# A change to a kernel

A Trainium2 kernel in raw Bass. Each change is traced through the code before it is run; then its result is given, and at the end why.

## The inputs

From the reference program:

~~~python
kernel_name = 'mk_metaformer_d2_conv_nchw1024_r4_6d2b71'
~~~

The reference program's inputs, by name, type and shape:

~~~text
x: float32 [16, 256, 16, 16]
L0_conv_conv_w: float32 [8, 8]
L0_conv_conv_b: float32 [8]
L0_conv_gn_w: float32 [8]
L0_conv_gn_b: float32 [8]
L0_ffn_gate_w: float32 [8, 256]
L0_ffn_w1: float32 [8, 512, 256]
L0_ffn_w2: float32 [8, 256, 512]
L0_ffn_w3: float32 [8, 512, 256]
L1_conv_weight: float32 [256, 256]
L1_conv_bias: float32 [256, 1]
L1_ffn_gate_w: float32 [256, 8]
L1_ffn_gate_b: float32 [8]
L1_ffn_w1: float32 [8, 256, 1024]
L1_ffn_b1: float32 [8, 1024]
L1_ffn_w2: float32 [8, 1024, 256]
L1_ffn_b2: float32 [8, 256]
~~~

## The kernel

This version passes the check below. Parts that the changes do not touch are left out, as marked.

~~~python
from contextlib import ExitStack
import concourse.bass as bass
from concourse import mybir
ALU = mybir.AluOpType
ACT = mybir.ActivationFunctionType
AX = mybir.AxisListType
F32 = mybir.dt.float32
F16 = mybir.dt.float16
I32 = mybir.dt.int32
U32 = mybir.dt.uint32
P = 128
NB, C, HW = 16, 256, 16
L = HW * HW
KC = C // P
HB = NB // 2
UT = L // P
NT = NB * UT
CG = 8
NG = P // CG
E = 8
FH = (512, 1024)
TILE = 256
TILES = (2 * NB * L + E * TILE) // TILE
XSCALE = 1024.0
BIG = 2.0 ** 14
def bass_metaformer(nc, x, conv_w, conv_b, gn_w, gn_b, gate0, w1, w2, w3, weight, bias,
                    gate1, gate1_b, v1, b1, v2, b2, out):
    ctx = ExitStack()
    with ctx:
        def sb(name, shape, dt=F32):
            return ctx.enter_context(nc.sbuf_tensor(name, shape, dt))
        def sem(name):
            return ctx.enter_context(nc.semaphore(name))
        def sem2(name):
            return [sem(f"{name}_{j}") for j in range(2)]
        sorted_x = nc.dram_tensor("sorted_x", ((TILES + 1) * TILE, 2 * C), F16, kind="Internal").ap()
        sorted_y = nc.dram_tensor("sorted_y", (TILES * TILE, C), F32, kind="Internal").ap()
        bank = [ctx.enter_context(nc.psum_tensor(f"bank{n}", [P, 512], F32)) for n in range(8)]
# ... lines 39 to 42 left out
        tok = sb("tok", [P, NT, C])
        region = sb("region", [P, 8192])
        wreg = sb("wreg", [P, 32768])
# ... lines 46 to 54 left out
        x_cols = region[:, 4608:5120].bitcast(F16).rearrange("p (k s n) -> p k s n", k=KC, s=2)
        y_rows = region[:, 5120:5632].rearrange("p (g c) -> p g c", g=2)
        stage1 = region[:, :].rearrange("p (j m n) -> p j m n", j=2, m=2)
        g = wreg[:, 0:8192].rearrange("p (k n) -> p k n", k=KC)
        gated = wreg[:, 8192:24576].rearrange("p (r k n) -> p r k n", r=2, k=KC)
        w1_s = wreg[:, 0:8192].bitcast(F16).rearrange("p (e k s n) -> p e k s n", e=E, k=KC, s=2)
        w3_s = wreg[:, 8192:16384].bitcast(F16).rearrange("p (e k s n) -> p e k s n", e=E, k=KC, s=2)
        w2_s = wreg[:, 16384:24576].bitcast(F16).rearrange("p (e c s n) -> p e c s n", e=E, c=4, s=2)
        stage0 = wreg[:, 24576:30720].rearrange("p (j m n) -> p j m n", j=2, m=3)
        v1_s = wreg[:, 0:16384].bitcast(F16).rearrange("p (e k s n) -> p e k s n", e=E, k=KC, s=2)
        v2_s = wreg[:, 16384:32768].bitcast(F16).rearrange("p (e c s n) -> p e c s n", e=E, c=8, s=2)
        x_in = region[:, 4096:5120].rearrange("p (j k n) -> p j k n", j=2, k=KC)
        mix = region[:, 5120:6144].rearrange("p (j r k n) -> p j r k n", j=2, r=2, k=KC)
        mix_flat = region[:, 5120:6144]
        sig_mix = region[:, 6144:7168].rearrange("p (j k n) -> p j k n", j=2, k=KC)
        own = iter((region[:, a:b] for a, b in [(7168 + 64 * n, 7232 + 64 * n) for n in range(7)]))
        four = lambda v: v.rearrange("p (r k b) -> p r k b", r=2, k=KC)
        coef, a_gn, b_gn, soft, shift, ends = (four(next(own)) for _ in range(6))
        soft_in = next(own)
# ... lines 74 to 86 left out
        st = sb("st", [P, NT, 6])
# ... lines 88 to 97 left out
        bias_row, ones_row = region[0:1, 0:C], region[0:1, C:C + P]
# ... lines 99 to 107 left out
        b1_t = sb("b1_t", [P, E, 8])
        peak = sb("peak", [P, E, 3])
        peak_all = sb("peak_all", [P, E, 3])
# ... lines 111 to 123 left out
        stats = sem("stats")
# ... lines 125 to 135 left out
        def pairs(eng, body, first=0):
            body(first)
            with eng.Fori(first + 1, HB) as i:
                body(i)
        def free(eng, semaphore, count):
            if not isinstance(count, int) or count > 0:
                eng.wait_ge(semaphore, count)
        zeros = wreg[:, 30720:32768]
        ZX = (TILES + 1) * TILE * 2 * C // P
        ZY = TILES * TILE * C // P
        ZERO_DMAS = -(-ZX // 4096) + -(-ZY // 2048)
        zeroed, zero_stored = sem("zeroed"), sem("zero_stored")
        nat_loaded, nat_turned, nat_copied, bias_loaded = sem("nat_loaded"), sem("nat_turned"), sem("nat_copied"), sem("bias_loaded")
        small_psum, small_ready = sem("small_psum"), sem("small_ready")
        gates_loaded, ones_set = sem("gates_loaded"), sem("ones_set")
        two = lambda name: [sem(f"{name}{f}") for f in range(2)]
        rows_hi, rows_ready = sem2("rows_hi"), sem2("rows_ready")
        router_psum, exp_in, exp_out = two("router_psum"), two("exp_in"), two("exp_out")
        hots_ready, counts_psum, slots_ready, scattered = two("hots_ready"), two("counts_psum"), two("slots_ready"), two("scattered")
        y_used = [sem(f"y_used_{n}") for n in range(4)]
        y_gathered = [sem(f"y_gathered_{n}") for n in range(4)]
        y_half = two("y_half")
        peak_ready, peak_spread = two("peak_ready"), two("peak_spread")
        stage_loaded = [sem2(f"stage_loaded{f}") for f in range(2)]
        w_scale, w_turned, w_hi, w_lo = two("w_scale"), sem("w_turned"), two("w_hi"), two("w_lo")
        pw_step = two("pw_step")
        fac_ready = two("fac_ready")
        xr_loaded, xr_turned, xc_ready = two("xr_loaded"), two("xr_turned"), two("xc_ready")
        z_ready, silu_done, hid_ready, hi_ready, lo_ready = two("z_ready"), two("silu_done"), sem("hid_ready"), two("hi_ready"), two("lo_ready")
        y_ready, y_copied, y_free = two("y_ready"), two("y_copied"), two("y_free")
        conv_psum, conv_added = sem2("conv_psum"), sem2("conv_added")
        block = ctx.enter_context(nc.Block())
        @block.sync
        def _(sp):
            def load_images(i):
                for j in range(2):
                    free(sp, x_turned[j], i)
                    sp.dma_start(x_in[:, j], x[bass.ds(2 * i + j, 1)].rearrange("a (k p) l -> p (a k) l", p=P)
                                 ).then_inc(x_loaded[j], 16)
                if isinstance(i, int):
                    sp.dma_start(conv1_nat, weight.rearrange("(q p) i -> p q i", p=P)).then_inc(nat_loaded, 16)
                    sp.dma_start(gate0_nat, gate0).then_inc(nat_loaded, 16)
                    sp.dma_start(b1_nat, b1.rearrange("e (c n) -> (e c) n", n=P)).then_inc(nat_loaded, 16)
            pairs(sp, load_images)
            sp.dma_start(small8[:, 0:CG], conv_w.rearrange("o i -> i o"), allow_slow_non_contiguous=True).then_inc(params, 16)
            for c, v in enumerate((conv_b, gn_w, gn_b)):
                sp.dma_start(small8[:, CG + c:CG + c + 1], v.rearrange("(c a) -> c a", a=1)).then_inc(params, 16)
# ... lines 183 to 192 left out
            def load_stage0(e, j):
                for m, w in enumerate((w1, w3)):
                    sp.dma_start(stage0[:, j, m].rearrange("p (c d) -> p c d", c=4),
                                 w[bass.ds(e, 1)].rearrange("a (c p) d -> p (a c) d", p=P)).then_inc(stage_loaded[0][j], 16)
                sp.dma_start(stage0[:, j, 2].rearrange("p (c h) -> p c h", c=KC),
                             w2[bass.ds(e, 1)].rearrange("a (c p) h -> p (a c) h", p=P)).then_inc(stage_loaded[0][j], 16)
            def load_stage1(e, j):
                sp.dma_start(stage1[:, j, 0].rearrange("p (c h) -> p c h", c=KC),
                             v1[bass.ds(e, 1)].rearrange("a (c p) h -> p (a c) h", p=P)).then_inc(stage_loaded[1][j], 16)
                sp.dma_start(stage1[:, j, 1].rearrange("p (c d) -> p c d", c=8),
                             v2[bass.ds(e, 1)].rearrange("a (c p) d -> p (a c) d", p=P)).then_inc(stage_loaded[1][j], 16)
            def load_rows(tile):
                return sp.dma_start(x_rows, sorted_x[bass.ds(tile * TILE, TILE)].rearrange("(g p) c -> p g c", p=P))
            for f, load in enumerate((load_stage0, load_stage1)):
                if f == 1:
                    sp.wait_ge(y_free[0], 16 * total + 16)
                for j in range(2):
                    load(j, j)
                with sp.Fori(1, E // 2) as i:
                    for j in range(2):
                        sp.wait_ge(w_lo[f], 2 * i + j - 1)
                        load(2 * i + j, j)
                if f == 1:
                    sp.wait_ge(w_lo[1], E)
                    sp.dma_start(bias_row, bias.rearrange("c a -> a c"), allow_slow_non_contiguous=True).then_inc(bias_loaded, 16)
                sp.wait_ge(scattered[f], 16 * 2 * NT)
                total = sp.value_load(bounds[0:1, E:E + 1], min_val=E, max_val=TILES)
                if f == 0:
# ... lines 221 to 230 left out
        CONSTS = 12
        @block.gpsimd
        def _(pool):
            ones = zeros[:, 0:P]
            nc.gpsimd.memset(ones, 1.0).then_inc(consts, 1)
            nc.gpsimd.memset(ident[:], 0.0).then_inc(consts, 1)
            nc.gpsimd.memset(zeros[:, P:2 * P], 0.0).then_inc(consts, 1)
            nc.gpsimd.memset(ones16[:], 1.0).then_inc(consts, 1)
            nc.gpsimd.iota(int_e[:, 0, :], [[-1, E]], base=E, channel_multiplier=0).then_inc(consts, 1)
            pool.wait_ge(consts, 5)
            nc.gpsimd.affine_select(out=ident[:], in_=ident[:], compare_op=ALU.not_equal, fill=1.0, base=0,
                                    pattern=[[-1, P]], channel_multiplier=1).then_inc(consts, 1)
# ... lines 243 to 245 left out
            nc.gpsimd.affine_select(out=grp, in_=ones.rearrange("p (g c) -> p g c", c=CG),
                                    compare_op=ALU.is_ge, fill=0.0, base=0,
                                    pattern=[[-CG, NG], [0, CG]], channel_multiplier=1).then_inc(consts, 1)
            nc.gpsimd.tensor_copy(rank[:], int_e[:, 0, :]).then_inc(consts, 1)
            pool.wait_ge(consts, 9)
            rep8 = repeat8.rearrange("p (g c) -> p g c", c=CG)
            nc.gpsimd.affine_select(out=rep8, in_=zeros[0:CG, P:2 * P].rearrange("p (g c) -> p g c", c=CG),
                                    compare_op=ALU.not_equal, fill=1.0, base=0, pattern=[[0, NG], [1, CG]],
                                    channel_multiplier=-1).then_inc(consts, 1)
            nc.gpsimd.tensor_copy(ident16[:], ident[:]).then_inc(consts, 1)
            nc.gpsimd.affine_select(out=grp, in_=grp, compare_op=ALU.is_ge, fill=0.0, base=CG - 1,
                                    pattern=[[CG, NG], [0, CG]], channel_multiplier=-1).then_inc(consts, 1)
            pool.wait_ge(consts, CONSTS)
            nc.gpsimd.memset(zeros, 0.0).then_inc(zeroed, 1)
            def scatter(f, t, k):
                nc.gpsimd.indirect_dma_start(sorted_x, bass.IndirectOffsetOnAxis(ap=slots[:, k, t:t + 1], axis=0),
                                             rows[:, t, :], None).then_inc(scattered[f], 16)
            def gather(f, t):
                free(pool, y_used[t % 4], HB * f + t // 4)
                to = (gath0, gath1)[f][t % 4]
                for k in range(2):
                    nc.gpsimd.indirect_dma_start(to[:, k, :], None, sorted_y,
                                                 bass.IndirectOffsetOnAxis(ap=slots[:, k, t:t + 1], axis=0)
                                                 ).then_inc(y_gathered[t % 4], 16)
            for f in range(2):
                pool.wait_ge(slots_ready[f], 1)
                for j in range(2):
                    pool.wait_ge(rows_ready[j], HB * (f + 1))
                if f == 0:
                    pool.wait_ge(zero_stored, 16 * ZERO_DMAS)
                for n in range(E):
                    if f == 0:
                        pool.wait_ge(peak_ready[f], n + 1)
                        nc.gpsimd.partition_all_reduce(peak_all[:, n], peak[:, n], P, bass.bass_isa.ReduceOp.max
                                                       ).then_inc(peak_spread[f], 1)
                    for t in range(4 * n, 4 * n + 4):
                        for k in range(2):
                            scatter(f, t, k)
                total = pool.value_load(bounds[0:1, E:E + 1], min_val=E, max_val=TILES)
                if f == 0:
                    for n in range(E):
                        pool.wait_ge(peak_ready[1], n + 1)
                        nc.gpsimd.partition_all_reduce(peak_all[:, n], peak[:, n], P, bass.bass_isa.ReduceOp.max
                                                       ).then_inc(peak_spread[1], 1)
                with pool.Fori(0, total) as n:
                    pool.wait_ge(xc_ready[f], n + 2)
                    pool.wait_ge(y_free[f], 16 * (n + 2))
                for t in range(NT):
                    gather(f, t)
        @block.tensor
        def _(pe):
            def norm_turn(s, i, j):
                pe.wait_ge(xn_ready[j], HB * s + i + 1)
                free(pe, xt_ready[j], HB * s + i)
                to = turn[j][:].rearrange("p (k n) -> p k n", k=KC)
                for k in range(KC):
                    for h in range(UT):
                        last = pe.transpose(to[:, k, h * P:(h + 1) * P], xn[:, j, h, k * P:(k + 1) * P], ident[:])
                last.then_inc(xn_turned[j], 1)
            def turn_images(i):
                for j in range(2):
                    pe.wait_ge(x_loaded[j], 16 * (i + 1))
                    free(pe, x_copied[j], i)
                    to = turn[j][:].rearrange("p (h c) -> p h c", h=UT)
                    for h in range(UT):
                        for k in range(KC):
                            last = pe.transpose(to[:, h, k * P:(k + 1) * P], x_in[:, j, k, h * P:(h + 1) * P], ident[:])
                    last.then_inc(x_turned[j], 1)
# ... lines 314 to 322 left out
            pe.wait_ge(params, 16 * 4)
            pe.matmul(misc[:, 0:CG + 3], repeat8, small8[:], start=True, stop=True).then_inc(small_psum, 1)
            def turn_normed(i):
                for j in range(2):
                    norm_turn(0, i, j)
            pairs(pe, turn_normed)
            pe.wait_ge(bd_ready, 1)
            for r in range(2):
                for k in range(KC):
                    pe.wait_ge(lines_ready, 2 * (r * KC + k) + 2)
                    pe.matmul(zb[2 * r + k][:], conv_bd[:], line[:, r, k].rearrange("p b l -> p (b l)"),
                              start=True, stop=True).then_inc(gates_psum, 1)
            pe.wait_ge(logit_ready, 1)
            pe.transpose(misc[0:64, 0:P], soft_in[:], ident[:]).then_inc(logit_turned, 1)
# ... lines 337 to 339 left out
            pe.matmul(misc[:, 256:256 + KC * NB], in_group[:], shift[:, 0].rearrange("p k b -> p (k b)"),
                      start=True, stop=True).then_inc(shift_psum, 1)
            def mix_units(i):
                for j in range(2):
# ... lines 344 to 359 left out
            def router(f, i, j):
                pe.wait_ge(xt_ready[j], HB * (2 * f + 1) + i + 1)
                for h in range(UT):
                    for k in range(KC):
                        last = pe.matmul(yb[:, bass.ds((4 * i + 2 * j + h) * E, E)], xt[:, j, k, h * P:(h + 1) * P],
                                         gate_w[:, f, k], start=(k == 0), stop=(k == KC - 1))
                last.then_inc(xt_used[j], 1)
            def routing(f):
                def units(i):
                    for j in range(2):
                        norm_turn(2 * f + 1, i, j)
                    for j in range(2):
                        router(f, i, j)
                pairs(pe, units)
                pe.wait_ge(hots_ready[f], 1)
                flat_hots = hots16[:].rearrange("p t e -> p (t e)")
                pe.matmul(misc[:, 0:NT * E], before16[:], flat_hots, start=True, stop=True)
                pe.matmul(misc[:, NT * E:2 * NT * E], ones16[:], flat_hots, start=True, stop=True).then_inc(counts_psum[f], 1)
            def stage_turns(i, j):
                e = 2 * i + j
                pe.wait_ge(stage_loaded[0][j], 48 * (i + 1))
                free(pe, w_lo[0], e)
                for m in range(2):
# ... lines 383 to 394 left out
            def turn_rows(f, tile):
                pe.wait_ge(xr_loaded[f], 16 * (tile + 1))
                for k in range(KC):
                    for s_ in range(2):
                        for r in range(2):
                            last = pe.transpose(x_turn16[:, k, s_, r * P:(r + 1) * P],
                                                x_rows[:, r, s_ * C + k * P:s_ * C + (k + 1) * P], ident16[:])
                last.then_inc(xr_turned[f], 1)
            PARTS = ((0, 0), (0, 1), (1, 0))
            def up(f, e, h):
                ws = ((w1_s, zb[2 * (h % 2)]), (w3_s, zb[2 * (h % 2) + 1])) if f == 0 else ((v1_s, zb[h]),)
                for w, z in ws:
                    for c in (2 * h, 2 * h + 1):
                        to = z[:, (c % 2) * TILE:(c % 2 + 1) * TILE]
                        for k in range(KC):
                            for ws_, xs_ in PARTS:
                                last = pe.matmul(to, w[:, e, k, ws_, c * P:(c + 1) * P], x_cols[:, k, xs_, :],
                                                 start=(k == 0 and ws_ + xs_ == 0), stop=(k == KC - 1 and ws_ == 1))
                last.then_inc(z_ready[f], 1)
# ... lines 414 to 426 left out
            def experts(f):
                halves = FH[f] // (2 * P)
                pe.wait_ge(w_lo[f], E)
                pe.wait_ge(fac_ready[f], 1)
                turn_rows(f, 0)
                edges = [pe.value_load(bounds[0:1, e:e + 1], min_val=0, max_val=TILES) for e in range(E + 1)]
                for e in range(E):
                    with pe.Fori(edges[e], edges[e + 1]) as n:
                        pe.wait_ge(xc_ready[f], n + 1)
                        for h in range(halves):
                            up(f, e, h)
                        for h in range(halves - 1):
                            down(f, e, n, h, halves)
                        turn_rows(f, n + 1)
                        down(f, e, n, halves - 1, halves)
# ... lines 442 to 448 left out
            pe.wait_ge(bias_loaded, 16)
            pe.wait_ge(ones_set, 1)
            def mix_channels(i):
                for j in range(2):
# ... lines 453 to 468 left out
            def turn_result(i):
                for j in range(2):
                    for h in range(UT):
                        pe.wait_ge(y_used[2 * j + h], HB + i + 1)
                    free(pe, fin_copied[j], i)
                    to = turn[j][:].rearrange("p (k n) -> p k n", k=KC)
                    for k in range(KC):
                        for h in range(UT):
                            last = pe.transpose(to[:, k, h * P:(h + 1) * P], xn[:, j, h, k * P:(k + 1) * P], ident[:])
                    last.then_inc(fin_turned[j], 1)
            pairs(pe, turn_result)
        @block.scalar
        def _(act):
            def deviation(s):
                act.wait_ge(var_ready[s], 1)
                r, v = (rstd[:], var[:]) if s < 4 else (rstd_gn, var_gn)
                act.activation(r, v, ACT.Sqrt).then_inc(sd_ready[s], 1)
            def copy_images(i):
                for j in range(2):
                    act.wait_ge(x_turned[j], i + 1)
                    act.activation(tok[:, bass.ds(4 * i + 2 * j, UT), :].rearrange("p h c -> p (h c)"),
                                   turn[j][:], ACT.Copy).then_inc(x_copied[j], 1)
# ... lines 491 to 493 left out
            act.activation(gate_w[:, 0].rearrange("p k e -> p (k e)"), zb[1][:, 0:KC * E], ACT.Copy).then_inc(nat_copied, 1)
            act.activation(b1_t[:].rearrange("p e c -> p (e c)"), zb[1][:, 64:128], ACT.Copy).then_inc(nat_copied, 1)
            act.wait_ge(small_psum, 1)
            act.activation(small[:], misc[:, 0:CG + 3], ACT.Copy).then_inc(small_ready, 1)
# ... lines 498 to 512 left out
            def mix_gates(i):
                for j in range(2):
                    act.wait_ge(mix_psum[j], i + 1)
                    free(act, mix_turned[j], i)
                    for k in range(KC):
                        last = act.activation(sig_mix[:, j, k], zb[j][:, k * L:(k + 1) * L], ACT.Sigmoid,
                                              bias=shift[:, 1, k, bass.ds(2 * i + j, 1)])
                    last.then_inc(mix_sig[j], 1)
            pairs(act, mix_gates)
            def to_columns(s, i, j):
                act.wait_ge(xn_turned[j], HB * s + i + 1)
                free(act, xt_used[j], HB * (s - 1) + i)
                act.activation(xt[:, j].rearrange("p k n -> p (k n)"), turn[j][:], ACT.Copy).then_inc(xt_ready[j], 1)
            def route(f):
                deviation(2 * f + 1)
                def units(i):
                    for j in range(2):
                        to_columns(2 * f + 1, i, j)
                        act.activation(rows[:, bass.ds(4 * i + 2 * j, UT), 0:C], xn[:, j], ACT.Copy, scale=XSCALE
                                       ).then_inc(rows_hi[j], 1)
                pairs(act, units)
                act.wait_ge(exp_in[f], 1)
                act.activation(ex, lg, ACT.Exp).then_inc(exp_out[f], 1)
            def columns16(f, tile):
                act.wait_ge(xr_turned[f], tile + 1)
                act.activation(x_cols.rearrange("p k s n -> p (k s n)"), turn[0][:].bitcast(F16), ACT.Copy
                               ).then_inc(xc_ready[f], 1)
            def experts(f):
                halves = FH[f] // (2 * P)
                columns16(f, 0)
                edges = [act.value_load(bounds[0:1, e:e + 1], min_val=0, max_val=TILES) for e in range(E + 1)]
                act.wait_ge(fac_ready[f], 1)
                for e in range(E):
                    with act.Fori(edges[e], edges[e + 1]) as n:
                        for h in range(halves):
                            act.wait_ge(z_ready[f], halves * n + h + 1)
                            if f == 0:
                                act.activation(gate_act[:, h], zb[2 * h][:], ACT.Silu, scale=fac[:, 0, e:e + 1]
                                               ).then_inc(silu_done[f], 1)
                                act.wait_ge(hid_ready, halves * n + h + 1)
                                act.activation(hid_hi[:, 2 * h:2 * h + 2].rearrange("p c n -> p (c n)"), hid[:, h], ACT.Copy
                                               ).then_inc(hi_ready[f], 1)
                            else:
                                for c in range(2):
                                    last = act.activation(gate_act[:, h, c * TILE:(c + 1) * TILE], zb[h][:, c * TILE:(c + 1) * TILE],
                                                          ACT.Silu, bias=b1_t[:, e, 2 * h + c:2 * h + c + 1], scale=fac[:, 0, e:e + 1])
                                last.then_inc(silu_done[f], 1)
                        columns16(f, n + 1)
                        if f == 0:
                            act.wait_ge(y_ready[f], n + 1)
                            act.wait_ge(y_free[f], 16 * (n + 1))
                            act.activation(y_rows.rearrange("p g c -> p (g c)"), yb[:], ACT.Copy, scale=fac[:, 2, e:e + 1]
                                           ).then_inc(y_copied[f], 1)
            route(0)
            with act.Fori(0, E // 2) as i:
                for j in range(2):
                    e = 2 * i + j
                    act.wait_ge(w_scale[0], e + 1)
                    for q in range(6):
                        act.wait_ge(w_turned, 6 * e + q + 1)
                        m, k = divmod(q, 2)
                        to = ((w1_s, w3_s)[m][:, bass.ds(e, 1), k, 0, :].rearrange("p a n -> p (a n)") if m < 2 else
                              w2_s[:, bass.ds(e, 1), 2 * k:2 * k + 2, 0, :].rearrange("p a c n -> p (a c) n"))
                        src = zb[q][:] if m < 2 else turn[k][:].rearrange("p (c n) -> p c n", c=2)
                        act.activation(to, src, ACT.Copy, scale=scl[:, bass.ds(e, 1), m:m + 1].rearrange("p a b -> p (a b)")
                                       ).then_inc(w_hi[0], 1)
            experts(0)
            with act.Fori(0, E // 2) as i:
                for j in range(2):
                    e = 2 * i + j
                    act.wait_ge(w_scale[1], e + 1)
                    for m, (w, c) in enumerate(((v1_s, KC), (v2_s, 8))):
                        act.activation(w[:, bass.ds(e, 1), :, 0, :].rearrange("p a c n -> p (a c) n"),
                                       stage1[:, j, m].rearrange("p (c n) -> p c n", c=c), ACT.Copy,
                                       scale=scl[:, bass.ds(e, 1), m:m + 1].rearrange("p a b -> p (a b)")).then_inc(w_hi[1], 1)
            deviation(2)
            with act.Fori(0, HB) as i:
                for j in range(2):
                    to_columns(2, i, j)
            route(1)
            experts(1)
            def store_result(i):
                for j in range(2):
                    act.wait_ge(fin_turned[j], i + 1)
                    free(act, fin_stored[j], 16 * i)
                    act.activation(xt[:, j].rearrange("p k n -> p (k n)"), turn[j][:], ACT.Copy).then_inc(fin_copied[j], 1)
                for j in range(2):
                    act.wait_ge(fin_copied[j], i + 1)
                    act.dma_start(out[bass.ds(2 * i + j, 1)].rearrange("a (k p) l -> p (a k) l", p=P), xt[:, j]
                                  ).then_inc(fin_stored[j], 16)
# ... lines 603 to 606 left out
        def _(dve):
            done = [0]
            def chain(ins):
                done[0] += 1
                ins.then_inc(step, 1)
                dve.wait_ge(step, done[0])
            def deviations(s, count, eps):
                a, b = (st[:] if s < 4 else st_gn), [(tmp if s < 4 else tmp_gn)[:, q, :] for q in range(4)]
                m, v, r = (mean[:], var[:], rstd[:]) if s < 4 else (mean_gn, var_gn, rstd_gn)
                chain(dve.tensor_tensor(b[0], a[:, :, 1], a[:, :, 4], ALU.add))
                chain(dve.tensor_tensor(b[1], a[:, :, 1], a[:, :, 4], ALU.subtract))
                chain(dve.tensor_tensor(b[2], a[:, :, 2], a[:, :, 5], ALU.add))
                chain(dve.tensor_scalar(m, b[0], 0.5, None, ALU.mult))
                chain(dve.scalar_tensor_tensor(b[3], b[1], 0.25, b[1], ALU.mult, ALU.mult))
                chain(dve.scalar_tensor_tensor(b[0], b[2], 1.0 / count, b[3], ALU.mult, ALU.add))
                dve.tensor_scalar(v, b[0], eps, None, ALU.add).then_inc(var_ready[s], 1)
                dve.wait_ge(sd_ready[s], 1)
                chain(dve.reciprocal(b[1], r))
                chain(dve.tensor_tensor(b[2], b[1], b[1], ALU.mult))
                chain(dve.tensor_tensor(b[3], b[2], v, ALU.mult))
                chain(dve.tensor_scalar(b[0], b[3], -0.5, 1.5, ALU.mult, ALU.add))
                chain(dve.tensor_tensor(r, b[1], b[0], ALU.mult))
            def tile_stats(s, i, j):
                for h in range(UT):
                    t = 4 * i + 2 * j + h
                    dve.bn_stats(st[:, bass.ds(t, 1), :].rearrange("p a b -> p (a b)"),
                                 tok[:, bass.ds(t, 1), :].rearrange("p a b -> p (a b)")).then_inc(stats, 1)
            def norm(s, i, j):
                if s % 2:
                    free(dve, rows_ready[j], HB * (s // 2) + i)
                free(dve, xn_turned[j], HB * s + i)
                for h in range(UT):
                    t = 4 * i + 2 * j + h
                    last = dve.tensor_scalar(xn[:, j, h], tok[:, bass.ds(t, 1), :].rearrange("p a b -> p (a b)"),
                                             mean[:, bass.ds(t, 1)], rstd[:, bass.ds(t, 1)], ALU.subtract, ALU.mult)
                last.then_inc(xn_ready[j], 1)
            with dve.Fori(0, HB) as i:
                for j in range(2):
                    dve.wait_ge(x_copied[j], i + 1)
                    tile_stats(0, i, j)
            dve.wait_ge(stats, NT * 1)
            deviations(0, C, 1e-6)
            def norm_units(i):
                for j in range(2):
                    norm(0, i, j)
# ... lines 652 to 658 left out
            for r, op in enumerate((ALU.add, ALU.max)):
                for k in range(KC):
                    v = g[:, k, :].rearrange("p (b h w) -> p b h w", b=NB, h=HW)
                    dve.tensor_reduce(line[:, r, k, :, 0:HW], v, AX.X, op).then_inc(lines_ready, 1)
                    dve.tensor_reduce(line[:, r, k, :, HW:2 * HW], v.rearrange("p b h w -> p b w h"), AX.X, op).then_inc(lines_ready, 1)
            for r in range(2):
                for k in range(KC):
# ... lines 666 to 717 left out
            def masks(i, j):
                free(dve, mix_psum[j], i)
                for r in range(2):
                    for k in range(KC):
                        last = dve.tensor_scalar(mix[:, j, r, k], in_group[:], coef[:, r, k, bass.ds(2 * i + j, 1)],
                                                 None, ALU.mult)
                last.then_inc(mix_ready[j], 1)
# ... lines 725 to 743 left out
            gate_units(HB - 1, False)
            dve.wait_ge(stats, NT * 2)
            def route(f):
                s = 2 * f + 1
                deviations(s, C, 1e-5)
                def units(i):
                    for j in range(2):
                        norm(s, i, j)
                    for j in range(2):
                        dve.wait_ge(rows_hi[j], HB * f + i + 1)
                        at = rows[:, bass.ds(4 * i + 2 * j, UT), :]
                        dve.scalar_tensor_tensor(at[:, :, C:2 * C], xn[:, j], XSCALE, at[:, :, 0:C], ALU.mult, ALU.subtract
                                                 ).then_inc(rows_ready[j], 1)
# ... lines 757 to 807 left out
                chain(dve.tensor_tensor(base, per_e[:, 0, :], need, ALU.subtract))
                chain(dve.tensor_scalar(per_e[:, 3, :], base, float(TILE), None, ALU.mult))
                chain(dve.tensor_tensor(slot_f, incl, tot, ALU.subtract))
                chain(dve.tensor_tensor(slot_f, slot_f, pre, ALU.add))
                chain(dve.tensor_tensor(slot_f, slot_f, over_t(per_e[:, 3, :]), ALU.add))
                for k, hot in enumerate((hot1, hot2)):
                    chain(dve.tensor_tensor(eq, slot_f, hot, ALU.mult))
                    chain(dve.tensor_reduce(red[:, k, :], eq, AX.X, ALU.add))
                dve.tensor_copy(slots[:], red[:]).then_inc(slots_ready[f], 1)
            def peaks(f, e, i, j):
                loads, parts = ((3, 3), (2, 2))[f]
                dve.wait_ge(stage_loaded[f][j], 16 * loads * (i + 1))
                at = lambda v: v[:, bass.ds(e, 1), :].rearrange("p a m -> p (a m)")
                stage = (stage0, stage1)[f]
                last = dve.tensor_reduce(at(peak)[:, 0:parts], stage[:, j], AX.X, ALU.max, apply_absolute_value=True)
                if f == 1:
                    last = dve.tensor_reduce(at(peak)[:, 2:3], b1_t[:, bass.ds(e, 1), :].rearrange("p a c -> p (a c)"),
                                             AX.X, ALU.max, apply_absolute_value=True)
                last.then_inc(peak_ready[f], 1)
                dve.wait_ge(peak_spread[f], e + 1)
                dve.tensor_scalar(at(pw).bitcast(U32), at(peak_all).bitcast(U32), 0x7F800000, None, ALU.bitwise_and
                                  ).then_inc(pw_step[f], 1)
                dve.wait_ge(pw_step[f], 3 * e + 1)
                dve.tensor_scalar(at(pw), at(pw), 2.0 ** -40, None, ALU.max).then_inc(pw_step[f], 1)
                dve.wait_ge(pw_step[f], 3 * e + 2)
                dve.reciprocal(at(inv), at(pw)).then_inc(pw_step[f], 1)
                dve.wait_ge(pw_step[f], 3 * e + 3)
                dve.tensor_scalar(at(scl), at(inv), BIG, None, ALU.mult).then_inc(w_scale[f], 1)
                dve.wait_ge(w_scale[f], e + 1)
            def lows0(e):
                for q in range(6):
                    m, k = divmod(q, 2)
                    dve.wait_ge(w_hi[0], 6 * e + q + 1)
                    if m < 2:
                        to, hi = ((w1_s, w3_s)[m][:, bass.ds(e, 1), k, s_, :].rearrange("p a n -> p (a n)") for s_ in (1, 0))
                        src = zb[q][:]
                    else:
                        to, hi = (w2_s[:, bass.ds(e, 1), 2 * k:2 * k + 2, s_, :].rearrange("p a c n -> p (a c) n") for s_ in (1, 0))
                        src = turn[k][:].rearrange("p (c n) -> p c n", c=2)
                    last = dve.scalar_tensor_tensor(to, src, scl[:, bass.ds(e, 1), m:m + 1].rearrange("p a b -> p (a b)"),
                                                    hi, ALU.mult, ALU.subtract)
                last.then_inc(w_lo[0], 1)
            def lows1(e, j):
                for m, (w, c) in enumerate(((v1_s, KC), (v2_s, 8))):
                    dve.wait_ge(w_hi[1], 2 * e + m + 1)
                    to, hi = (w[:, bass.ds(e, 1), :, s_, :].rearrange("p a c n -> p (a c) n") for s_ in (1, 0))
                    last = dve.scalar_tensor_tensor(to, stage1[:, j, m].rearrange("p (c n) -> p c n", c=c),
                                                    scl[:, bass.ds(e, 1), m:m + 1].rearrange("p a b -> p (a b)"),
                                                    hi, ALU.mult, ALU.subtract)
                last.then_inc(w_lo[1], 1)
            def factors(f):
                p = [pw[:, :, m] for m in range(3)]
                if f == 0:
                    chain(dve.tensor_scalar(fac[:, 0], p[0], 2.0 ** -24, None, ALU.mult))
                    chain(dve.tensor_scalar(fac[:, 1], inv[:, :, 0], 2.0 ** -27, None, ALU.mult))
                    chain(dve.scalar_tensor_tensor(per_e[:, 0], p[0], 2.0 ** -11, p[1], ALU.mult, ALU.mult))
                    last = dve.tensor_tensor(fac[:, 2], per_e[:, 0], p[2], ALU.mult)
                else:
                    chain(dve.tensor_scalar(fac[:, 0], p[0], 2.0 ** -24, None, ALU.mult))
                    chain(dve.scalar_tensor_tensor(per_e[:, 0], p[2], 2.0 ** -8, p[0], ALU.mult, ALU.max))
                    chain(dve.reciprocal(per_e[:, 1], per_e[:, 0]))
                    chain(dve.tensor_scalar(fac[:, 1], per_e[:, 1], 2.0 ** 5, None, ALU.mult))
                    last = dve.scalar_tensor_tensor(fac[:, 2], per_e[:, 0], 2.0 ** -19, p[1], ALU.mult, ALU.mult)
                last.then_inc(fac_ready[f], 1)
                dve.wait_ge(fac_ready[f], 1)
            def experts(f):
                halves = FH[f] // (2 * P)
                edges = [dve.value_load(bounds[0:1, e:e + 1], min_val=0, max_val=TILES) for e in range(E + 1)]
                for e in range(E):
                    with dve.Fori(edges[e], edges[e + 1]) as n:
                        for h in range(halves):
                            dve.wait_ge(silu_done[f], halves * n + h + 1)
                            to_hi, to_lo = (v[:, 2 * h:2 * h + 2].rearrange("p c n -> p (c n)") for v in (hid_hi, hid_lo))
                            if f == 0:
                                dve.scalar_tensor_tensor(hid[:, h], zb[2 * h + 1][:], fac[:, 1, e:e + 1], gate_act[:, h],
                                                         ALU.mult, ALU.mult).then_inc(hid_ready, 1)
                                dve.wait_ge(hi_ready[f], halves * n + h + 1)
                                dve.tensor_tensor(to_lo, hid[:, h], to_hi, ALU.subtract).then_inc(lo_ready[f], 1)
                            else:
                                dve.tensor_scalar(to_hi, gate_act[:, h], fac[:, 1, e:e + 1], None, ALU.mult
                                                  ).then_inc(hi_ready[f], 1)
                                dve.wait_ge(hi_ready[f], halves * n + h + 1)
                                dve.scalar_tensor_tensor(to_lo, gate_act[:, h], fac[:, 1, e:e + 1], to_hi, ALU.mult, ALU.subtract
                                                         ).then_inc(lo_ready[f], 1)
                        if f == 1:
                            dve.wait_ge(y_ready[f], n + 1)
                            dve.wait_ge(y_free[f], 16 * (n + 1))
                            dve.scalar_tensor_tensor(y_rows, yb[:].rearrange("p (g c) -> p g c", g=2), fac[:, 2, e:e + 1],
                                                     b2_all[:, e].unsqueeze(1).to_broadcast([P, 2, C]), ALU.mult, ALU.add
                                                     ).then_inc(y_copied[f], 1)
            def combine(f, i, q, to):
                t = 4 * i + q
                y = (gath0, gath1)[f][q]
                row = tok[:, bass.ds(t, 1), :].rearrange("p a c -> p (a c)")
                w = lambda k: top[:, 2 + k, bass.ds(t, 1)]
                dve.wait_ge(y_gathered[q], 32 * (HB * f + i + 1))
                dve.scalar_tensor_tensor(row, y[:, 0], w(0), row, ALU.mult, ALU.add).then_inc(y_half[f], 1)
                dve.wait_ge(y_half[f], t + 1)
                return dve.scalar_tensor_tensor(row if to is None else to, y[:, 1], w(1), row, ALU.mult, ALU.add)
            route(0)
            with dve.Fori(0, E // 2) as i:
                for j in range(2):
                    peaks(0, 2 * i + j, i, j)
                    lows0(2 * i + j)
            dve.wait_ge(w_lo[0], E)
            factors(0)
            experts(0)
            with dve.Fori(0, E // 2) as i:
                for j in range(2):
                    peaks(1, 2 * i + j, i, j)
                    lows1(2 * i + j, j)
            dve.wait_ge(w_lo[1], E)
            factors(1)
            dve.memset(ones_row, 1.0).then_inc(ones_set, 1)
            with dve.Fori(0, NT // 4) as i:
                for q in range(4):
                    combine(0, i, q, None).then_inc(y_used[q], 1)
                for q in range(4):
                    dve.wait_ge(y_used[q], i + 1)
                    t = 4 * i + q
                    dve.bn_stats(st[:, bass.ds(t, 1), :].rearrange("p a b -> p (a b)"),
                                 tok[:, bass.ds(t, 1), :].rearrange("p a b -> p (a b)")).then_inc(stats, 1)
            dve.wait_ge(stats, NT * 3)
            deviations(2, C, 1e-6)
            with dve.Fori(0, HB) as i:
                for j in range(2):
                    norm(2, i, j)
                for j in range(2):
                    dve.wait_ge(conv_psum[j], i + 1)
                    t = tok[:, bass.ds(4 * i + 2 * j, UT), :].rearrange("p h c -> p (h c)")
                    dve.tensor_tensor(t, t, zb[j][:], ALU.add).then_inc(conv_added[j], 1)
                for j in range(2):
                    dve.wait_ge(conv_added[j], i + 1)
                    tile_stats(3, i, j)
            dve.wait_ge(stats, NT * 4)
            route(1)
            experts(1)
            def final_units(i):
                for j in range(2):
                    free(dve, fin_turned[j], i)
                    for h in range(UT):
                        last = combine(1, i, 2 * j + h, xn[:, j, h])
                        last.then_inc(y_used[2 * j + h], 1)
            pairs(dve, final_units)
_INS = ["x", "L0_conv_conv_w", "L0_conv_conv_b", "L0_conv_gn_w", "L0_conv_gn_b", "L0_ffn_gate_w", "L0_ffn_w1",
        "L0_ffn_w2", "L0_ffn_w3", "L1_conv_weight", "L1_conv_bias", "L1_ffn_gate_w", "L1_ffn_gate_b", "L1_ffn_w1",
        "L1_ffn_b1", "L1_ffn_w2", "L1_ffn_b2"]
def kernel(**inputs):
# ... lines 956 to 962 left out
    for name in _INS:
# ... lines 964 to 967 left out
        args.append(nc.dram_tensor(f"in_{name}_dram", a.shape, _mybir.dt.from_np(a.dtype), kind="ExternalInput").ap())
    args.append(nc.dram_tensor("out_dram", (NB, C, L), _mybir.dt.float32, kind="ExternalOutput").ap())
# ... lines 970 to 973 left out
~~~

## The check

Each version is built for the chip and then run in the instruction-level simulator with its race detector on. The run must end, and the outputs must be finite and agree with the reference within bounds. A version can fail by a data race, a semaphore race, a deadlock, NaN or inf, wrong values, a read of memory that it has not written, or a refusal by the build. The simulator fills memory that was never written with NaN and refuses most reads of bytes that still belong to an earlier tile.

## Change 1, to the kernel above

~~~diff
--- before.py
+++ after.py
@@ -61,6 +61,7 @@
         w3_s = wreg[:, 8192:16384].bitcast(F16).rearrange("p (e k s n) -> p e k s n", e=E, k=KC, s=2)
         w2_s = wreg[:, 16384:24576].bitcast(F16).rearrange("p (e c s n) -> p e c s n", e=E, c=4, s=2)
         stage0 = wreg[:, 24576:30720].rearrange("p (j m n) -> p j m n", j=2, m=3)
+        scan1 = wreg[:, 24576:32768].rearrange("p (j m n) -> p j m n", j=2, m=2)
         v1_s = wreg[:, 0:16384].bitcast(F16).rearrange("p (e k s n) -> p e k s n", e=E, k=KC, s=2)
         v2_s = wreg[:, 16384:32768].bitcast(F16).rearrange("p (e c s n) -> p e c s n", e=E, c=8, s=2)
         x_in = region[:, 4096:5120].rearrange("p (j k n) -> p j k n", j=2, k=KC)
@@ -155,7 +156,8 @@
         y_used = [sem(f"y_used_{n}") for n in range(4)]
         y_gathered = [sem(f"y_gathered_{n}") for n in range(4)]
         y_half = two("y_half")
-        peak_ready, peak_spread = two("peak_ready"), two("peak_spread")
+        peak_ready, peak_spread = sem("peak_ready"), two("peak_spread")
+        scan_loaded, scanned = sem2("scan_loaded"), sem("scanned")
         stage_loaded = [sem2(f"stage_loaded{f}") for f in range(2)]
         w_scale, w_turned, w_hi, w_lo = two("w_scale"), sem("w_turned"), two("w_hi"), two("w_lo")
         pw_step = two("pw_step")
@@ -267,6 +269,21 @@
                     nc.gpsimd.indirect_dma_start(to[:, k, :], None, sorted_y,
                                                  bass.IndirectOffsetOnAxis(ap=slots[:, k, t:t + 1], axis=0)
                                                  ).then_inc(y_gathered[t % 4], 16)
+            def scan_second_mixture():
+                def load(e):
+                    pool.dma_start(scan1[:, e % 2, 0].rearrange("p (c h) -> p c h", c=KC),
+                                   v1[e].rearrange("(c p) h -> p c h", p=P)).then_inc(scan_loaded[e % 2], 16)
+                    pool.dma_start(scan1[:, e % 2, 1].rearrange("p (c d) -> p c d", c=8),
+                                   v2[e].rearrange("(c p) d -> p c d", p=P)).then_inc(scan_loaded[e % 2], 16)
+                pool.wait_ge(w_lo[0], E)
+                for e in range(2):
+                    load(e)
+                for e in range(E - 2):
+                    pool.wait_ge(scanned, e + 1)
+                    load(e + 2)
+                pool.wait_ge(scanned, E)
+                nc.gpsimd.partition_all_reduce(peak_all[:].rearrange("p e m -> p (e m)"), peak[:].rearrange("p e m -> p (e m)"),
+                                               P, bass.bass_isa.ReduceOp.max).then_inc(peak_spread[1], 1)
             for f in range(2):
                 pool.wait_ge(slots_ready[f], 1)
                 for j in range(2):
@@ -275,20 +292,16 @@
                     pool.wait_ge(zero_stored, 16 * ZERO_DMAS)
                 for n in range(E):
                     if f == 0:
-                        pool.wait_ge(peak_ready[f], n + 1)
+                        pool.wait_ge(peak_ready, n + 1)
                         nc.gpsimd.partition_all_reduce(peak_all[:, n], peak[:, n], P, bass.bass_isa.ReduceOp.max
-                                                       ).then_inc(peak_spread[f], 1)
+                                                       ).then_inc(peak_spread[0], 1)
                     for t in range(4 * n, 4 * n + 4):
                         for k in range(2):
                             scatter(f, t, k)
                 total = pool.value_load(bounds[0:1, E:E + 1], min_val=E, max_val=TILES)
                 if f == 0:
-                    for n in range(E):
-                        pool.wait_ge(peak_ready[1], n + 1)
-                        nc.gpsimd.partition_all_reduce(peak_all[:, n], peak[:, n], P, bass.bass_isa.ReduceOp.max
-                                                       ).then_inc(peak_spread[1], 1)
-                with pool.Fori(0, total) as n:
-                    pool.wait_ge(xc_ready[f], n + 2)
+                    scan_second_mixture()
+                with pool.Fori(total - 1, total) as n:
                     pool.wait_ge(y_free[f], 16 * (n + 2))
                 for t in range(NT):
                     gather(f, t)
@@ -577,10 +590,11 @@
                         act.activation(to, src, ACT.Copy, scale=scl[:, bass.ds(e, 1), m:m + 1].rearrange("p a b -> p (a b)")
                                        ).then_inc(w_hi[0], 1)
             experts(0)
+            act.wait_ge(w_scale[1], 1)
             with act.Fori(0, E // 2) as i:
                 for j in range(2):
                     e = 2 * i + j
-                    act.wait_ge(w_scale[1], e + 1)
+                    act.wait_ge(stage_loaded[1][j], 32 * (i + 1))
                     for m, (w, c) in enumerate(((v1_s, KC), (v2_s, 8))):
                         act.activation(w[:, bass.ds(e, 1), :, 0, :].rearrange("p a c n -> p (a c) n"),
                                        stage1[:, j, m].rearrange("p (c n) -> p c n", c=c), ACT.Copy,
@@ -814,26 +828,28 @@
                     chain(dve.tensor_tensor(eq, slot_f, hot, ALU.mult))
                     chain(dve.tensor_reduce(red[:, k, :], eq, AX.X, ALU.add))
                 dve.tensor_copy(slots[:], red[:]).then_inc(slots_ready[f], 1)
-            def peaks(f, e, i, j):
-                loads, parts = ((3, 3), (2, 2))[f]
-                dve.wait_ge(stage_loaded[f][j], 16 * loads * (i + 1))
-                at = lambda v: v[:, bass.ds(e, 1), :].rearrange("p a m -> p (a m)")
-                stage = (stage0, stage1)[f]
-                last = dve.tensor_reduce(at(peak)[:, 0:parts], stage[:, j], AX.X, ALU.max, apply_absolute_value=True)
-                if f == 1:
-                    last = dve.tensor_reduce(at(peak)[:, 2:3], b1_t[:, bass.ds(e, 1), :].rearrange("p a c -> p (a c)"),
-                                             AX.X, ALU.max, apply_absolute_value=True)
-                last.then_inc(peak_ready[f], 1)
-                dve.wait_ge(peak_spread[f], e + 1)
+            def peaks(e, i, j):
+                dve.wait_ge(stage_loaded[0][j], 16 * 3 * (i + 1))
+                at = peak[:, bass.ds(e, 1), :].rearrange("p a m -> p (a m)")
+                dve.tensor_reduce(at, stage0[:, j], AX.X, ALU.max, apply_absolute_value=True).then_inc(peak_ready, 1)
+                scales(0, e + 1, 3 * e, lambda v: v[:, bass.ds(e, 1), :].rearrange("p a m -> p (a m)"))
+            def scales(f, spread, steps, at):
+                dve.wait_ge(peak_spread[f], spread)
                 dve.tensor_scalar(at(pw).bitcast(U32), at(peak_all).bitcast(U32), 0x7F800000, None, ALU.bitwise_and
                                   ).then_inc(pw_step[f], 1)
-                dve.wait_ge(pw_step[f], 3 * e + 1)
+                dve.wait_ge(pw_step[f], steps + 1)
                 dve.tensor_scalar(at(pw), at(pw), 2.0 ** -40, None, ALU.max).then_inc(pw_step[f], 1)
-                dve.wait_ge(pw_step[f], 3 * e + 2)
+                dve.wait_ge(pw_step[f], steps + 2)
                 dve.reciprocal(at(inv), at(pw)).then_inc(pw_step[f], 1)
-                dve.wait_ge(pw_step[f], 3 * e + 3)
+                dve.wait_ge(pw_step[f], steps + 3)
                 dve.tensor_scalar(at(scl), at(inv), BIG, None, ALU.mult).then_inc(w_scale[f], 1)
-                dve.wait_ge(w_scale[f], e + 1)
+                dve.wait_ge(w_scale[f], spread)
+            def scan1_peaks(e):
+                dve.wait_ge(scan_loaded[e % 2], 32 * (e // 2 + 1))
+                last = dve.tensor_reduce(peak[:, e, 0:2], scan1[:, e % 2], AX.X, ALU.max, apply_absolute_value=True)
+                if e == E - 1:
+                    last = dve.tensor_reduce(peak[:, :, 2], b1_t[:], AX.X, ALU.max, apply_absolute_value=True)
+                last.then_inc(scanned, 1)
             def lows0(e):
                 for q in range(6):
                     m, k = divmod(q, 2)
@@ -895,6 +911,8 @@
                             dve.scalar_tensor_tensor(y_rows, yb[:].rearrange("p (g c) -> p g c", g=2), fac[:, 2, e:e + 1],
                                                      b2_all[:, e].unsqueeze(1).to_broadcast([P, 2, C]), ALU.mult, ALU.add
                                                      ).then_inc(y_copied[f], 1)
+                    if f == 0:
+                        scan1_peaks(e)
             def combine(f, i, q, to):
                 t = 4 * i + q
                 y = (gath0, gath1)[f][q]
@@ -907,26 +925,27 @@
             route(0)
             with dve.Fori(0, E // 2) as i:
                 for j in range(2):
-                    peaks(0, 2 * i + j, i, j)
+                    peaks(2 * i + j, i, j)
                     lows0(2 * i + j)
             dve.wait_ge(w_lo[0], E)
             factors(0)
             experts(0)
+            scales(1, 1, 0, lambda v: v.rearrange("p e m -> p (e m)"))
             with dve.Fori(0, E // 2) as i:
                 for j in range(2):
-                    peaks(1, 2 * i + j, i, j)
-                    lows1(2 * i + j, j)
+                    e = 2 * i + j
+                    for q in range(4):
+                        combine(0, e, q, None).then_inc(y_used[q], 1)
+                    dve.wait_ge(stage_loaded[1][j], 32 * (i + 1))
+                    lows1(e, j)
+                    for q in range(4):
+                        dve.wait_ge(y_used[q], e + 1)
+                        t = 4 * e + q
+                        dve.bn_stats(st[:, bass.ds(t, 1), :].rearrange("p a b -> p (a b)"),
+                                     tok[:, bass.ds(t, 1), :].rearrange("p a b -> p (a b)")).then_inc(stats, 1)
             dve.wait_ge(w_lo[1], E)
+            dve.memset(ones_row, 1.0).then_inc(ones_set, 1)
             factors(1)
-            dve.memset(ones_row, 1.0).then_inc(ones_set, 1)
-            with dve.Fori(0, NT // 4) as i:
-                for q in range(4):
-                    combine(0, i, q, None).then_inc(y_used[q], 1)
-                for q in range(4):
-                    dve.wait_ge(y_used[q], i + 1)
-                    t = 4 * i + q
-                    dve.bn_stats(st[:, bass.ds(t, 1), :].rearrange("p a b -> p (a b)"),
-                                 tok[:, bass.ds(t, 1), :].rearrange("p a b -> p (a b)")).then_inc(stats, 1)
             dve.wait_ge(stats, NT * 3)
             deviations(2, C, 1e-6)
             with dve.Fori(0, HB) as i:
~~~

### Trace

1. Hunks in order.
 - `scan1`: view of wreg 24576:32768, 2 x 2 x 2048 words.
 - Semaphores: `peak_ready` becomes one, `scan_loaded` (two) and `scanned` are new.
 - Pool: `scan_second_mixture` loads v1/v2 into scan1 and does one all-reduce over peak. The per-expert all-reduces of mixture 1 go. The y_free loop shrinks to one trip, and its `xc_ready` wait goes.
 - ACT: one `w_scale[1]` wait, then `stage_loaded[1][j]` per expert.
 - DVE: `peaks` is split into `peaks`, `scales` and `scan1_peaks`. The scan sits in experts(0) after each expert's loop.
 - DVE tail: combine(0) and bn_stats are interleaved with lows1, and the `ones_row` memset precedes factors(1).

2. Shapes. scan1 has 8192 words, so n = 2048. v1[e] is 256 x 1024, giving c=2, h=1024, which is 2048. v2[e] is 1024 x 256, giving c=8, d=256, also 2048. The reduce of [P,2,2048] writes `peak[:, e, 0:2]`. The reduce of b1_t [P,8,8] writes `peak[:, :, 2]`, [P,8] with step 3. Both are legal VectorE SBUF operands, and all three columns of peak are written before the all-reduce.

3. Is scan1 free when loaded? It covers stage0 (24576:30720) and zeros (30720:32768). Pool has waited `zero_stored` at its full count before any scatter, so the zero DMAs have read their source. It then waits `w_lo[0] >= 8`. Each w_lo follows six w_hi, which follow the six w_turned of the PE reads of stage0, and the DVE reduce of stage0 is earlier on the DVE. Every reader of stage0 that is printed is behind that wait. Whether an unseen view such as hid shares this tail is not printed.

4. Scan loop by hand. load(0) and load(1) raise scan_loaded[0] and [1] to 32. DVE at e=0 waits 32 and raises scanned to 1. Pool then issues load(2) into slot 0, reaching 64. DVE at e=2 waits 32*(1+1)=64. At e=7 it waits 32*4=128 on slot 1, whose four loads give 128. Each refill follows the scan of its slot, so no wait can be met by a later load's partial increments. The Trainium skill warns of two in-flight DMAs sharing a semaphore, but here both belong to one wait for the full 32.

5. At e=7 only the second reduce increments `scanned`. Does the pool see `peak[:, 7, 0:2]`? The skill states that VectorE is strict FIFO and that a semaphore attached to an engine instruction fires on its completion. The first reduce is older in that queue; the earlier `peaks` for f=1 had the same two-reduce shape.

6. Deadlock around the scan? Pool's progress to the scan needs slots_ready, rows_ready, zero_stored and peak_ready up to 8, all produced before experts(0). It then waits w_lo[0], also earlier. DVE in experts(0) waits on Pool only for the scan loads, which Pool issues after `w_lo[0]` and, from the third on, after `scanned` of an earlier expert. PE and ACT wait on DVE meanwhile, with no edge back to Pool. Each expert's scan runs once whatever its count of tiles, since the call is outside Fori. No cycle.

7. `scales(1, 1, 0, ...)`: peak_spread[1] reaches 1 once. pw_step[1] counts 1, 2, 3 against steps+1..3. w_scale[1] reaches 1, and ACT waits 1. For f=0: spread e+1 and steps 3e, as before. The lambda calls `v.rearrange` on pw, peak_all, inv and scl without `[:]`; is that a build refusal? The printed code puts `[:]` first on such names. No printed rule refuses it, so this is a residual risk only.

8. ACT writes v1_s and v2_s over w1_s, w3_s, w2_s and scan1. Removed: w_scale[1] >= e+1, which implied the DVE had seen the stage. Now `stage_loaded[1][j] >= 32*(i+1)` stands directly. SP issues stage1 only after `y_free[0] >= 16*total+16`, hence after the last PE down. Every scan1 read is before scanned = 8, peak_spread[1], w_scale[1]. At i=3, j=1 the wait is 128, the sum of four pairs. SP's next load waits w_lo[1] >= 2i+j-1, which follows both the ACT and the DVE read of that slot.

9. Pool loop: `Fori(total - 1, total)` gives n = total-1 and waits 16*(total+1), the earlier final value. total is at least 8, so the trip exists. What did `xc_ready[f] >= total+1` cover? For f=0, ACT runs columns16(total) before the y_rows copy, so y_free covers it, and also the PE and SP reads of tile total. For f=1 the DVE makes y_copied, so ACT's last write of x_cols (region 4608:5120) is not ordered before the gathers. Does gath1 lie on x_cols? Its definition is left out, so no fault can be shown. PE's turn_rows(total) precedes the last down, so x_rows and earlier x_cols reads are covered.

10. gath0 during staging: in the old code the first four gathers could already run beside stage1 loads and v1_s writes, after the same y_free count. All four gath0 buffers therefore had to be disjoint from region and from v1_s/v2_s. Reading them earlier in combine adds no overlap.

11. Interleaved loop: e = 0, 5, 7. combine waits y_gathered[q] >= 32(e+1); y_half[0] >= 4e+q+1; y_used[q] reaches e+1. Gather for t waits t//4, so e=7 needs y_used 7, given by trip 6. NT/4 = 8 = E, so 32 tiles are covered, and bn_stats adds 32 to reach NT*3. Gathers depend on the scan, on y_free and on `y_used`, hence on lows1 of earlier trips only; ACT depends on `w_scale[1]` and the stage1 loads, and SP's refills on `w_lo[1]` of earlier experts. Trips advance without a cycle. bn_stats follows the y_used wait for the row it reads.

12. `ones_row` lies in region 256:384, inside stage1. It is set after w_lo[1] = 8, so both stage1 readers are through. factors(1) writes fac after lows1 has waited w_hi[1], which ACT issues after experts(0), so ACT's last fac read is earlier. scl is rewritten only after all w_hi[0].

13. Weighing: no printed line fails. The riskiest new access is the scan DMA into wreg 24576:32768 beside experts(0), closed by `pool.wait_ge(w_lo[0], E)` and the zero_stored wait. What remains is unseen layout (gath1 against x_cols, hid against the wreg tail) and the bare `rearrange`. The forecast is a pass.

Verdict before the run: it passes the check (chance of passing: 77 in 100).

### Result

The version failed with a data race.

~~~text
PsumBankConflict: PSUM bank conflict (core 0): PE WRITE(bank0) and the earlier Activation READ(bank0) both use PSUM bank 0, partitions 0-31, and nothing orders them: the earlier instruction is Activation instruction #751 and engine PE is only synchronized with Activation instructions through #750.
Prior Instruction I-5045 : ACT Activation wait:S[xr_turned1]>=R[Activation_tmp_5042] out=[dt.float16@region_set+9216:[[16384, 128], [1, 1024]]] in=[dt.float16@bank0_set:[[1024, 128], [1, 1024]], 0, 1, 0] func=ActivationFunctionType.Copy  update:S[xc_ready1]++1
Current Instruction I-3839 :  PE Matmult wait:S[y_used_1]>=9 out=[dt.float32@bank0_set:[[512, 128], [1, 128]]] in=[dt.float32@ident_set:[[128, 128], [1, 128]], dt.float32@xn_set:[[1024, 128], [1, 128]]] start_tensor_calc=True stop_tensor_calc=True is_transpose=True tile_size=(128, 128) tile_position=(0, 0) 
~~~

## Trying a fix

PE's transpose in turn_result, waiting y_used_1 >= 9 (HB + i + 1 at i = 0), writes bank0. The prior instruction, ACT's columns16(1, total), waits on xr_turned1, reads bank0 and raises xc_ready1. PE knows ACT only through #750; this read is #751. Mixture 1's y_copied comes from DVE, so y_free[1] never covers that last columns16. The old Pool loop did: at n = total - 1 it waited xc_ready[f] >= total + 1 before the gathers, which lead through y_gathered and y_used to PE. Deleting `pool.wait_ge(xc_ready[f], n + 2)` set the race off. Step 9 saw the lost order only for x_cols. A repair can order the last copy before turn_result. Pool already has total in a loop register, and its wait orders the gathers too.

~~~diff
--- before.py
+++ after.py
@@ -303,4 +303,5 @@
                     scan_second_mixture()
                 with pool.Fori(total - 1, total) as n:
+                    pool.wait_ge(xc_ready[f], n + 2)
                     pool.wait_ge(y_free[f], 16 * (n + 2))
                 for t in range(NT):
~~~

The single trip waits xc_ready[f] >= total + 1, exactly the copies ACT makes: columns16(f, 0) plus one per tile. Every gather, hence every y_used that turn_result awaits, then follows ACT #751. Mixture 0 already had this order through ACT's y_copied, so its wait adds no cycle; ACT's last copy needs no gather of its mixture. No memory or semaphore is added. The run had reached turn_result, so the remaining risk is a hidden later race or wrong values. Chance of passing: 90 in 100.

The patched version passed the check.

The pass confirms that ordering ACT's last read before the gathers removes the race, and that no second fault in the check lay behind it; the patched version was not run on a chip. The patch cures the fault and keeps the scan and the one-trip loop. It gives up one deletion of the change. For mixture 0 the restored wait adds no order that `y_free[0]` lacks, and no run tested the line for mixture 1 alone. The SP lines that should wait for `y_copied` and raise `y_free` are left out, so what is said of mixture 0 rests on reading them that way.

## Why change 1 failed

Two engines may touch one PSUM bank and quadrant only with a signal that orders them. The Trainium skill's PSUM page says that a TensorE write against a ScalarE read of one bank and quadrant raises PSUM_COLLISION and spoils data. Before the change, Pool's wait on `xc_ready` at the last trip protected these lines. Whether the two would overlap on a chip, with a store and the gathers between them, is not run and not settled.

The trace in hindsight. Step 9 went wrong. It asked the right question, "What did `xc_ready[f] >= total+1` cover?", and found that for f=1 ACT's last `columns16` is not ordered before the gathers. It then followed only the output, "ACT's last write of x_cols", and let the matter rest on where gath1 lies. The same instruction also reads: its input is `turn[0][:].bitcast(F16)`.

The next user of `turn[0]` is printed: `turn_result` takes `to = turn[j][:]` and waits only for `y_used[2 * j + h]` and, from the second trip, `fin_copied[j]`. Its `free(pe, fin_copied[j], i)` is empty at i=0. Walking those waits back to `y_gathered` and the pool loop would have shown the deleted wait as the only printed link to that last ACT read.

Step 13 then listed only the gath1 overlap as left from that gap, so "no printed line fails" was false. In the patched version the gath1 suspicion does not arise, since the restored wait orders that write too.

Step 10 was false as well, though no failure came of it. Before the change, Pool waited `peak_ready[1]` up to 8 before its first gather, and the DVE raised the eighth only after the stage1 loads of expert 7 had landed. Those gathers could run beside the last expert's staging, but not beside the stage1 loads, so the old code did not show that gath0 is disjoint from all of `region`. The change does move the gathers earlier; that they are safe there is shown only by the patched version's pass, since the layout of gath0 is left out. Step 9's account of mixture 0 holds.

To carry over. When a wait on an engine's signal is removed, list every operand of the signalling instruction, its PSUM input as well as its output, and of the earlier instructions on its engine that the wait also covered, and trace the next user of each on other engines back to another signal. Do this separately for each loop variant where a different engine produces the later signal.
